# A change to a kernel

A Trainium2 kernel in raw Bass for eight cores. Each change is traced through the code before it is run; then its result is given, and at the end why.

## The inputs

From the reference program:

~~~python
kernel_name = 'mk_seq_postln_d1_jaxref_2048_a7640d'
def setup_inputs(seed: int = 0):
    np.random.seed(seed)
    _w = jnp.asarray
    def _L0_attn_setup():
        import jax, jax.numpy as jnp
        import numpy as np
        B, S, D, H = (2, 2048, 2048, 16)
        HD = D // H
        key = jax.random.key(seed)
        kx, kq, kk, kv, ko = jax.random.split(key, 5)
        scale = 1.0 / np.sqrt(D)
        return {'x': jax.random.normal(kx, (B, S, D), dtype=jnp.float32), 'wq': jax.random.normal(kq, (D, D), dtype=jnp.float32) * scale, 'wk': jax.random.normal(kk, (D, D), dtype=jnp.float32) * scale, 'wv': jax.random.normal(kv, (D, D), dtype=jnp.float32) * scale, 'wo': jax.random.normal(ko, (D, D), dtype=jnp.float32) * scale}
    _L0_attn_in = _L0_attn_setup()
    def _L0_ffn_setup():
        import jax, jax.numpy as jnp
        import numpy as np
        RANK = 64
        SCALING = 1.0 / RANK
        TEMPERATURE = 1.0
        key = jax.random.key(seed)
        k_x, k_a, k_b, k_w = jax.random.split(key, 4)
        B_, S, D = (4, 2048, 2048)
        E, R, O = (8, RANK, 2048)
        x = jax.random.normal(k_x, (B_, S, D), dtype=jnp.float32)
        A = jax.random.normal(k_a, (E, R, D), dtype=jnp.float32) * (1.0 / np.sqrt(D))
        Bw = jax.random.normal(k_b, (E, O, R), dtype=jnp.float32) * 0.02
        Wr = jax.random.normal(k_w, (E, D), dtype=jnp.float32) * (1.0 / np.sqrt(D))
        br = jnp.zeros((E,), dtype=jnp.float32)
        return {'x': x, 'A': A, 'B': Bw, 'Wr': Wr, 'br': br}
    _L0_ffn_in = _L0_ffn_setup()
    _d = {
        "L0_attn_x": _L0_attn_in["x"],
        "L0_attn_wq": _L0_attn_in["wq"],
        "L0_attn_wk": _L0_attn_in["wk"],
        "L0_attn_wv": _L0_attn_in["wv"],
        "L0_attn_wo": _L0_attn_in["wo"],
        "L0_ffn_A": _L0_ffn_in["A"],
        "L0_ffn_B": _L0_ffn_in["B"],
        "L0_ffn_Wr": _L0_ffn_in["Wr"],
        "L0_ffn_br": _L0_ffn_in["br"],
    }
    _x0 = _d["L0_attn_x"]
    _d["L0_attn_x"] = jax.random.normal(jax.random.fold_in(jax.random.key(seed), 1), (4, 4096, 2048), dtype=_x0.dtype)
    del _x0
    return _d
~~~

## The kernel

This version passes the check below. Lines that stand in the diff are not repeated here, as marked.

~~~python
import numpy as np
import ml_dtypes
import concourse.bass as bass
import concourse.mybir as mybir
from concourse.bass_utils import run_bass_kernel_spmd
F32 = mybir.dt.float32
BF16 = mybir.dt.bfloat16
AF = mybir.ActivationFunctionType
ALU = mybir.AluOpType
AX = mybir.AxisListType
D = 2048
S = 4096
NQ = 2048
H = 16
HD = 128
NE = 8
RK = 64
EPS = 1e-5
def dap(t, off, dims):
    return bass.AP(t, off, [list(d) for d in dims])
def build_nc():
    nc = bass.Bass("TRN2", target_bir_lowering=False)
    xch = nc.dram_tensor("xch", [8, 128, 8192], F32, kind="ExternalInput")
    xres = nc.dram_tensor("xres", [4, 128, 8192], F32, kind="ExternalInput")
    wh = nc.dram_tensor("wh", [H, 128, 6144], F32, kind="ExternalInput")
    woch = nc.dram_tensor("woch", [4, 128, 8192], F32, kind="ExternalInput")
    ATd = nc.dram_tensor("ATd", [128, 16 * NE * RK], F32, kind="ExternalInput")
    BTd = nc.dram_tensor("BTd", [128, 4 * D], F32, kind="ExternalInput")
    WrTd = nc.dram_tensor("WrTd", [128, 16 * NE], F32, kind="ExternalInput")
    brb = nc.dram_tensor("brb", [128, NE], F32, kind="ExternalInput")
    identd = nc.dram_tensor("identd", [128, 128], BF16, kind="ExternalInput")
    y = nc.dram_tensor("y", [NQ, D], F32, kind="ExternalOutput")
    xbf = nc.dram_tensor("xbf", [8, 4, 128, 2048], BF16)
    adram = nc.dram_tensor("adram", [H, 128, NQ], BF16)
    from contextlib import ExitStack
    ctx = ExitStack()
    e = ctx.enter_context
    big1 = e(nc.sbuf_tensor("big1", [128, 32768], BF16))
    big2 = e(nc.sbuf_tensor("big2", [128, 32768], BF16))
# ... lines 40 to 51 stand in the diff
    obuf = [big3[:, 24576 + i * 4096:24576 + (i + 1) * 4096].bitcast(F32) for i in range(2)]
    ost = [e(nc.sbuf_tensor(f"ost{i}", [128, 512], BF16)) for i in range(2)]
    negm = e(nc.sbuf_tensor("negm", [128, 12], F32))
    negM = e(nc.sbuf_tensor("negM", [128, 4], F32))
    lsum = e(nc.sbuf_tensor("lsum", [128, 12], F32))
# ... lines 57 to 64 stand in the diff
    lgts = e(nc.sbuf_tensor("lgts", [128, 16], F32))
    wrtb = e(nc.sbuf_tensor("wrtb", [128, 128], BF16))
    brs = e(nc.sbuf_tensor("brs", [128, NE], F32))
# ... lines 68 to 78 stand in the diff
    sLd, sLdG = sem("ld"), sem("ldg")
    sW0, sW = sem("w0"), [sem("wa"), sem("wb")]
    sX, sXS = [sem("x0"), sem("x1")], [sem("xs0"), sem("xs1")]
# ... lines 82 to 110 stand in the diff
    for i in range(8):
        c_item[("xr" if i % 2 else "wo", i // 2)] = (i % 3, 16 * (i // 3 + 1))
    def x1T_block(mc, qt):
        base = (mc % 4) * 2048 + qt * 128
        return B_[mc // 4][:, base:base + 128]
    def vch_router(qt):
        return 14 + 4 * qt + (7 if qt >= 8 else 0)
    def sch_router(qt):
        return 3 + qt + (1 if qt >= 8 else 0)
    with nc.Block() as block:
# ... lines 121 to 134 stand in the diff
            eng.dma_start(wrtb[:, :], WrTd.ap()[:, :]).then_inc(sLdG, 16)
            for p in range(2):
                eng.wait_ge(sXS[p], 64)
            for hp in range(1, H):
# ... lines 139 to 152 stand in the diff
                eng.dma_start(B_[i][:, 0:heads * 2048],
                              dap(adram, 4 * i * 128 * NQ, [[NQ, 128], [128 * NQ, heads], [1, NQ]])
                              ).then_inc(sB[i], 16)
            for i in range(8):
                slot, g = i % 3, i // 2
                if i == 0:
                    eng.wait_ge(sAV, NG - 4)
                elif i < 3:
                    eng.wait_ge(sAV, NG)
                elif (i - 3) % 2 == 0:
                    eng.wait_ge(sOP, 16 * ((i - 3) // 2 + 1))
                else:
                    eng.wait_ge(sR1, 16 * ((i - 3) // 2 + 1))
                eng.dma_start(C_[slot][:, :], (xres if i % 2 else woch).ap()[g, :, :]).then_inc(sC[slot], 16)
            eng.wait_ge(sOP, 64)
            eng.dma_start(C_[0][:, :], ATd.ap()[:, :]).then_inc(sWF, 16)
            eng.wait_ge(sR1, 64)
            eng.dma_start(C_[1][:, :], BTd.ap()[:, :]).then_inc(sBC, 16)
        @block.sync
        def _(eng):
            for i, (dst, src) in enumerate(((identb, identd), (brs, brb))):
# ... lines 174 to 217 stand in the diff
                    eng.wait_ge(sOUT, 16 * qt)
                eng.dma_start(y.ap()[qt * 128:(qt + 1) * 128, :], obuf[qt % 2]).then_inc(sOUT, 16)
# ... lines 220 to 250 stand in the diff
                    mm = eng.matmul(psS[:, (s % 2) * 1024 + j * 512:(s % 2) * 1024 + (j + 1) * 512],
                                    QB[h % 2][:, r * 128:(r + 1) * 128],
# ... lines 253 to 285 stand in the diff
                eng.wait_ge(sB[i], 16)
            for gq in range(64):
                g, qt, half = gq // 16, gq % 16, gq % 2
                if qt == 0:
                    eng.wait_ge(sC[c_item[("wo", g)][0]], c_item[("wo", g)][1])
                if gq > 1:
                    eng.wait_ge(sR1, gq - 1)
                for dc in range(16):
                    mm = eng.matmul(psD[:, half * 512:(half + 1) * 512],
                                    B_[dc // 4][:, (dc % 4) * 2048 + qt * 128:(dc % 4) * 2048 + (qt + 1) * 128],
# ... lines 296 to 304 stand in the diff
                    eng.wait_ge(sLdG, 16)
                    eng.wait_ge(sLd, 32)
                if qt > 1:
# ... lines 308 to 324 stand in the diff
                for oc in range(4):
                    yi = qt * 4 + oc
                    if yi > 1:
                        eng.wait_ge(sX2, yi - 1)
                    for pair in range(4):
                        mm = eng.matmul(psE[:, (yi % 2) * 512:(yi % 2 + 1) * 512],
                                        C_[2][:, pair * 2048 + qt * 128:pair * 2048 + (qt + 1) * 128],
                                        C_[1][:, pair * 2048 + oc * 512:pair * 2048 + (oc + 1) * 512],
                                        start=(pair == 0), stop=(pair == 3))
                    mm.then_inc(sYY, 1)
# ... lines 335 to 354 stand in the diff
                b = (R % 3) * 4
                eng.wait_ge(sN, R + 1)
                eng.activation(fch[:, b:b + 4], negm[:, b:b + 4], AF.Exp, scale=np.float32(-1.0),
# ... lines 358 to 386 stand in the diff
                eng.activation(X[:, :], src, AF.Square, accum_out=stcol[:, col:col + 1]).then_inc(sSQ, 1)
            def deviation(lo, b, s2, vch):
                eng.wait_ge(sVCH, vch)
                eng.activation(stcol[:, b + lo:b + lo + 8], stcol[:, s2 + lo:s2 + lo + 8], AF.Sqrt,
                               bias=np.float32(EPS)).then_inc(sSCH, 1)
            for qt in range(16):
                eng.wait_ge(sR1, 48 + qt + 1)
# ... lines 394 to 411 stand in the diff
                    deviation(0, 16, 48, vch_router(7) + 4 + 4)
            deviation(8, 16, 48, vch_router(15) + 4 + 4)
        @block.vector
        def _(eng):
            def maximum(s):
                R, c = s // 4, s % 4
                b = (R % 3) * 4
                eng.wait_ge(sS, s + 1)
                eng.reduce_max(negm[:, b + c:b + c + 1], psS[:, (s % 2) * 1024:(s % 2 + 1) * 1024],
                               axis=AX.X, negate=True).then_inc(sM, 1)
                if c == 3:
                    eng.wait_ge(sM, s + 1)
                    eng.tensor_reduce(negM[:, R % 3:R % 3 + 1], negm[:, b:b + 4], axis=AX.X,
                                      op=ALU.min).then_inc(sN, 1)
            def gains(R):
                b = (R % 3) * 4
                eng.wait_ge(sF, R + 1)
                eng.wait_ge(sE, 4 * R + 4)
                eng.tensor_mul(den[:, 0:4], fch[:, b:b + 4], lsum[:, b:b + 4]).then_inc(sDV, 1)
                eng.wait_ge(sDV, 3 * R + 1)
                eng.reduce_sum(den[:, 4:5], den[:, 0:4], axis=AX.X).then_inc(sDV, 1)
                eng.wait_ge(sDV, 3 * R + 2)
                eng.reciprocal(den[:, 5:6], den[:, 4:5]).then_inc(sDV, 1)
                eng.wait_ge(sDV, 3 * R + 3)
                eng.tensor_scalar(gch[:, b:b + 4], fch[:, b:b + 4], den[:, 5:6], None, ALU.mult).then_inc(sG, 1)
            def rescale(R, c):
# ... lines 438 to 446 stand in the diff
                    if c == 0:
                        gains(R)
                    elif c < 3:
                        rescale(R, 2 * c - 2)
                        rescale(R, 2 * c - 1)
# ... lines 452 to 457 stand in the diff
                eng.tensor_scalar(cols(a), cols(s1), float(1.0 / D), None, ALU.mult).then_inc(sVCH, 1)
                eng.tensor_scalar(cols(b), cols(s2), float(1.0 / D), None, ALU.mult).then_inc(sVCH, 1)
                eng.wait_ge(sVCH, vch + 2)
                eng.tensor_mul(cols(s1), cols(a), cols(a)).then_inc(sVCH, 1)
                eng.wait_ge(sVCH, vch + 3)
                eng.tensor_sub(cols(s2), cols(b), cols(s1)).then_inc(sVCH, 1)
                eng.wait_ge(sSCH, sch + 1)
                eng.reciprocal(cols(s1), cols(b)).then_inc(sVCH, 1)
                eng.wait_ge(sVCH, vch + 5)
                eng.tensor_mul(cols(b), cols(a), cols(s1)).then_inc(sVCH, 1)
                eng.wait_ge(sVCH, vch + 6)
                eng.tensor_scalar(cols(s2), cols(b), -1.0, None, ALU.mult).then_inc(sVCH, 1)
            for gq in range(64):
                g, qt, half = gq // 16, gq % 16, gq % 2
                sxr, cxr = c_item[("xr", g)]
                eng.wait_ge(sOP, gq + 1)
                if qt == 0:
                    eng.wait_ge(sC[sxr], cxr)
                eng.tensor_add(A_[qt][:, g * 512:(g + 1) * 512], psD[:, half * 512:(half + 1) * 512],
                               C_[sxr][:, qt * 512:(qt + 1) * 512]).then_inc(sR1, 1)
                if g == 3:
                    eng.wait_ge(sR1, 48 + qt + 1)
                    eng.reduce_sum(stcol[:, qt:qt + 1], A_[qt][:, :], axis=AX.X).then_inc(sST, 1)
                    if qt % 8 == 7:
                        eng.wait_ge(sST, qt + 1)
                        eng.wait_ge(sSQ, qt + 1)
                        ln_finalize(0, 16, 32, 48, qt - 7, 7 * (qt // 8), qt // 8)
            def write_y(qt, vch):
                eng.wait_ge(sVCH, vch)
                if qt > 1:
                    eng.wait_ge(sOUT, 16 * (qt - 1))
                eng.tensor_scalar(obuf[qt % 2], A_[qt][:, :], stcol[:, 32 + qt:33 + qt],
                                  stcol[:, 48 + qt:49 + qt], ALU.mult, ALU.add).then_inc(sN2, 1)
            for qt in range(16):
                eng.wait_ge(sVCH, 7 if qt < 8 else 14)
                eng.tensor_scalar(A_[qt][:, :], A_[qt][:, :], stcol[:, qt:qt + 1], stcol[:, 16 + qt:17 + qt],
                                  ALU.mult, ALU.add).then_inc(sN1, 1)
            for qt in range(16):
                hf, v0, s0 = qt % 2, vch_router(qt), sch_router(qt)
                lg8 = lgts[:, hf * 8:hf * 8 + 8]
                eng.wait_ge(sH, qt + 1)
                if qt == 0:
# ... lines 500 to 506 stand in the diff
                eng.reduce_max(smf[:, 16:17], lg8, axis=AX.X, negate=True).then_inc(sVCH, 1)
                eng.reduce_max(smf[:, 17:18], lg8, axis=AX.X).then_inc(sVCH, 1)
                eng.wait_ge(sSCH, s0)
                eng.reciprocal(smf[:, 19:20], smf[:, 18:19]).then_inc(sVCH, 1)
                eng.tensor_scalar(smf[:, 8:16], lg8, smf[:, 17:18], None, ALU.is_ge).then_inc(sVCH, 1)
                eng.wait_ge(sVCH, v0 + 4)
                eng.tensor_scalar(coefT[:, qt * 8:(qt + 1) * 8], smf[:, 8:16], smf[:, 19:20],
                                  None, ALU.mult).then_inc(sCO, 1)
                eng.wait_ge(sCO, qt + 1)
                if qt >= 2:
                    eng.wait_ge(sTXS, 4 * (qt - 1))
                for ex in range(NE):
                    ts = eng.tensor_scalar(mh[:, hf * 512 + ex * 64:hf * 512 + (ex + 1) * 64],
                                           psD[:, hf * 512 + ex * 64:hf * 512 + (ex + 1) * 64],
                                           coefT[:, qt * 8 + ex:qt * 8 + ex + 1], None, ALU.mult)
                ts.then_inc(sMK, 1)
                for oc in range(4):
                    yi = qt * 4 + oc
                    eng.wait_ge(sYY, yi + 1)
                    eng.scalar_tensor_tensor(A_[qt][:, oc * 512:(oc + 1) * 512],
                                             psE[:, (yi % 2) * 512:(yi % 2 + 1) * 512], 1.0 / 64.0,
                                             A_[qt][:, oc * 512:(oc + 1) * 512],
                                             ALU.mult, ALU.add).then_inc(sX2, 1)
                eng.wait_ge(sX2, 4 * (qt + 1))
                eng.reduce_sum(stcol[:, 32 + qt:33 + qt], A_[qt][:, :], axis=AX.X).then_inc(sST, 1)
                if qt == 7:
                    eng.wait_ge(sST, 24)
                    eng.wait_ge(sSQ, 24)
                    ln_finalize(32, 48, 0, 16, 0, v0 + 4, s0)
                if qt >= 8:
                    write_y(qt - 8, vch_router(8))
            eng.wait_ge(sST, 32)
            eng.wait_ge(sSQ, 32)
            ln_finalize(32, 48, 0, 16, 8, vch_router(15) + 4, sch_router(15))
            for qt in range(8, 16):
                write_y(qt, vch_router(15) + 4 + 7)
    ctx.close()
    return nc
_NC_CACHE = None
def _get_nc():
    global _NC_CACHE
    if _NC_CACHE is None:
        _NC_CACHE = build_nc()
    return _NC_CACHE
def columns(a, n):
    w = a.shape[1] // n
    return np.ascontiguousarray(a.reshape(16, 128, n, w).transpose(2, 1, 0, 3).reshape(n, 128, 16 * w))
def make_in_maps(L0_attn_x, L0_attn_wq, L0_attn_wk, L0_attn_wv, L0_attn_wo,
                 L0_ffn_A, L0_ffn_B, L0_ffn_Wr, L0_ffn_br):
    x = np.asarray(L0_attn_x, dtype=np.float32)
    per_head = [columns(np.asarray(w, np.float32).T, H) for w in (L0_attn_wk, L0_attn_wq, L0_attn_wv)]
    A = np.asarray(L0_ffn_A, np.float32).transpose(2, 0, 1).reshape(D, NE * RK)
    B = np.asarray(L0_ffn_B, np.float32).transpose(0, 2, 1).reshape(4, 128, D)
    shared = {
        "wh": np.ascontiguousarray(np.concatenate(per_head, axis=2)),
        "woch": columns(np.asarray(L0_attn_wo, np.float32).T, 4),
        "ATd": columns(A, 1)[0],
        "BTd": np.ascontiguousarray(B.transpose(1, 0, 2).reshape(128, 4 * D)),
        "WrTd": columns(np.asarray(L0_ffn_Wr, np.float32).T, 1)[0],
        "brb": np.ascontiguousarray(
            np.broadcast_to(np.asarray(L0_ffn_br, np.float32).reshape(1, NE), (128, NE))),
        "identd": np.eye(128, dtype=ml_dtypes.bfloat16),
    }
    in_maps = []
    for c in range(8):
        b, hf = c // 2, c % 2
        own = x[b, hf * NQ:(hf + 1) * NQ, :]
        oth = x[b, (1 - hf) * NQ:(2 - hf) * NQ, :]
        m = dict(shared)
        m["xch"] = columns(np.concatenate([own.T, oth.T], axis=1), 8)
        m["xres"] = columns(own, 4)
        in_maps.append(m)
    return in_maps
def kernel(**inputs):
    in_maps = make_in_maps(**inputs)
    nc = _get_nc()
    res = run_bass_kernel_spmd(nc, in_maps, core_ids=list(range(8)))
    out = np.empty((4, 4096, 2048), dtype=np.float32)
    for c in range(8):
        b, hf = c // 2, c % 2
        out[b, hf * NQ:(hf + 1) * NQ, :] = res.results[c]["y"]
    return out
~~~

## The check

Each version is built for the chip and then run in the instruction-level simulator with its race detector on. The run must end, and the outputs must be finite and agree with the reference within bounds. A version can fail by a data race, a semaphore race, a deadlock, NaN or inf, wrong values, a read of memory that it has not written, or a refusal by the build. The simulator fills memory that was never written with NaN and refuses most reads of bytes that still belong to an earlier tile. The race detector takes semaphore waits and drains, with what follows from them, as order. Queue order serves between TensorE's matmuls and transposes, except in the row-tile case below; on another engine it does not order a compute instruction's write after an earlier compute instruction's read, whatever the distance. It also counts as data races, when nothing orders them, two engines on one PSUM bank and 32-partition quadrant, reads included; two matmuls from different row tiles of one tiling mode into one bank and quadrant; and two Pool instructions in which different Q7 cores both read or both write the same 16 partitions, the cores being counted from each operand's start partition. A wait on an engine's compute instruction covers its earlier compute instructions. Most reads of SBUF or PSUM bytes last written under another tensor's name are refused, padding included.

## Change 1, to the kernel above

~~~diff
--- before.py
+++ after.py
@@ -40,12 +40,13 @@
     big3 = e(nc.sbuf_tensor("big3", [128, 32768], BF16))
     XB = [big1[:, i * 8192:(i + 1) * 8192] for i in range(2)]
     WB = [big1[:, 16384 + i * 6144:16384 + (i + 1) * 6144] for i in range(2)]
-    VT = big1[:, 28672:32768]
+    VT = [big1[:, 28672 + i * 512:28672 + (i + 1) * 512] for i in range(2)]
     PT = [big2[:, i * 16384:(i + 1) * 16384] for i in range(2)]
     KB = [big3[:, i * 10240:i * 10240 + 4096] for i in range(2)]
     VB = [big3[:, i * 10240 + 4096:i * 10240 + 8192] for i in range(2)]
     QB = [big3[:, i * 10240 + 8192:(i + 1) * 10240] for i in range(2)]
-    PB = [big3[:, 20480 + i * 4096:20480 + (i + 1) * 4096] for i in range(3)]
+    pb3 = e(nc.sbuf_tensor("pb3", [128, 4096], BF16))
+    PB = [big3[:, 20480 + i * 4096:20480 + (i + 1) * 4096] for i in range(3)] + [pb3[:, :]]
     A_ = [big2[:, i * 2048:(i + 1) * 2048] for i in range(16)]
     B_ = [big1[:, i * 8192:(i + 1) * 8192] for i in range(4)]
     C_ = [big3[:, i * 8192:(i + 1) * 8192] for i in range(3)]
@@ -57,8 +58,8 @@
     fch = e(nc.sbuf_tensor("fch", [128, 12], F32))
     gch = e(nc.sbuf_tensor("gch", [128, 12], F32))
     den = e(nc.sbuf_tensor("den", [128, 8], F32))
-    X = e(nc.sbuf_tensor("X", [128, 2048], BF16))
-    mh = e(nc.sbuf_tensor("mh", [128, 1024], BF16))
+    X = pb3[:, 0:2048]
+    mh = pb3[:, 2048:3072]
     coefT = e(nc.sbuf_tensor("coefT", [128, 128], F32))
     stcol = e(nc.sbuf_tensor("stcol", [128, 64], F32))
     smf = e(nc.sbuf_tensor("smf", [128, 32], F32))
@@ -68,11 +69,13 @@
     identb = e(nc.sbuf_tensor("identb", [128, 128], BF16))
     with nc.psum_tensor("psS", [128, 2048], F32) as psS, \
             nc.psum_tensor("psP", [128, 1024], F32) as psP, \
-            nc.psum_tensor("psO", [128, 1024], F32) as psO:
+            nc.psum_tensor("psO", [128, 512], F32) as psO, \
+            nc.psum_tensor("psQ", [128, 1024], BF16) as psQ:
         pass
-    psA = e(nc.psum_tensor("psA", [128, 1024], F32))
+    psA = e(nc.psum_tensor("psA", [128, 512], F32))
     psD = e(nc.psum_tensor("psD", [128, 1024], F32))
-    psT = e(nc.psum_tensor("psT", [128, 2048], BF16))
+    psT = e(nc.psum_tensor("psT", [128, 1024], BF16))
+    psX = e(nc.psum_tensor("psX", [128, 2048], BF16))
     psE = e(nc.psum_tensor("psE", [128, 1024], F32))
     def sem(name):
         return e(nc.semaphore("s_" + name))
@@ -82,29 +85,62 @@
     sPJ, sPE = sem("proj"), sem("projev")
     sS, sM, sE = sem("score"), sem("max"), sem("exp")
     sN, sF, sG, sDV, sRS = sem("negmax"), sem("factor"), sem("gain"), sem("den"), sem("scaled")
-    sT = [sem("pt%d" % j) for j in range(4)]
-    sV, sAV, sO = sem("vt"), sem("av"), sem("oev")
+    sTP, sTA, sTD = sem("turned"), sem("turnedA"), sem("turnedD")
+    sAV, sO = sem("av"), sem("oev")
     sOS = [sem("ost0"), sem("ost1")]
     sB = [sem("bl%d" % j) for j in range(4)]
     sC = [sem("c0"), sem("c1"), sem("c2")]
     sOP, sR1, sST, sSQ = sem("op"), sem("r1"), sem("st1"), sem("sq1")
     sVCH, sSCH, sN1 = sem("vch"), sem("sch"), sem("n1")
     sTX, sTXS = sem("tx"), sem("txes")
-    sTD = [sem("td%d" % qt) for qt in range(16)]
+    sXT, sXE = sem("x1t"), sem("x1te")
     sWF, sBC, sH, sLG, sCO, sMK = sem("wF"), sem("bc"), sem("h"), sem("lg"), sem("co"), sem("mk")
     sYY, sX2, sN2, sOUT = sem("yy"), sem("x2"), sem("n2"), sem("out")
     NSTEP = 64 * H
     NRB = 16 * H
     NG = 4 * H
-    LAG = 7
+    TLAG = 10
+    VLAG = TLAG + 17
+    TINY = float(2.0 ** -126)
+    jobs, job_no, bank_of, prev_user = [], {}, [], []
+    units = [[] for _ in range(H + 1)]
+    def add_job(item, bank):
+        p = len(jobs)
+        prev_user.append(max([q for q in range(max(0, p - 6), p) if bank_of[q] == bank], default=-1))
+        job_no[item] = p
+        jobs.append(item)
+        bank_of.append(bank)
+        return p
+    mm_jobs = 0
+    for hp in range(H):
+        for t in range(8):
+            for kind in (("K", "Q", "V") if t < 4 else ("K", "V")):
+                bank = mm_jobs % 2
+                mm_jobs += 1
+                back = (hp, t - 1) if t else (hp - 1, 7)
+                if kind == "V" and back[0] >= 0:
+                    q = add_job(("T",) + back, 1 - bank)
+                    p = add_job((kind, hp, t), bank)
+                    units[hp] += [(p, k) for k in range(8)] + [(q, 0)] + [(p, k) for k in range(8, 16)]
+                else:
+                    p = add_job((kind, hp, t), bank)
+                    units[hp] += [(p, k) for k in range(16)]
+    units[H] = [(add_job(("T", H - 1, 7), mm_jobs % 2), 0)]
+    def pass_of(p):
+        return jobs[p][1] + (jobs[p][0] == "T" and jobs[p][2] == 7)
+    def turn_units(s):
+        hp = s // 64 + 1
+        n = len(units[hp])
+        if hp == H:
+            return units[hp] if s % 64 == 6 else []
+        return [units[hp][u] for u in range(n) if u * 64 // n == s % 64]
+    def turn_jobs(s):
+        return [p for p, k in turn_units(s) if k == (15 if jobs[p][0] != "T" else 0)]
+    AV_FIRST = [0, 0, 3] + [6 + 2 * i for i in range(14)]
+    def evac_count(i):
+        return (3 * (i // 4) + i % 4, i // 4 + 1)
     def x_scratch(t):
         return dap(xbf, t * 128 * 8192, [[2048, 128], [128 * 2048, 4], [1, 2048]])
-    def job(i):
-        return (i // 3, i % 3) if i < 12 else (4 + (i - 12) // 2, 2 * ((i - 12) % 2))
-    def k_job(t):
-        return 3 * t if t < 4 else 12 + 2 * (t - 4)
-    def v_job(t):
-        return 3 * t + 2 if t < 4 else 13 + 2 * (t - 4)
     def x_count(hp, t):
         return 16 * (4 * hp + t // 2 + 1)
     c_item = {}
@@ -121,14 +157,14 @@
         @block.gpsimd
         def _(eng):
             def weights(hp):
-                eng.wait_ge(sPJ, 20 * (hp - 1))
+                eng.wait_ge(sPJ, job_no[("V", hp - 2, 7)] + 1)
                 eng.dma_start(WB[hp % 2][:, :], wh.ap()[hp, :, :]).then_inc(sW[hp % 2], 16)
             eng.dma_start(WB[0][:, 0:2048], wh.ap()[0, :, 0:2048]).then_inc(sW0, 16)
             eng.dma_start(XB[0][:, :], xch.ap()[0, :, :]).then_inc(sX[0], 16)
             eng.dma_start(WB[0][:, 2048:6144], wh.ap()[0, :, 2048:6144]).then_inc(sW[0], 16)
             eng.dma_start(XB[1][:, :], xch.ap()[1, :, :]).then_inc(sX[1], 16)
             for t in range(2, 8):
-                eng.wait_ge(sPJ, v_job(t - 2) + 1)
+                eng.wait_ge(sPJ, job_no[("V", 0, t - 2)] + 1)
                 eng.wait_ge(sXS[t % 2], 16 * (t // 2))
                 eng.dma_start(XB[t % 2][:, :], xch.ap()[t, :, :]).then_inc(sX[t % 2], 16)
             eng.dma_start(WB[1][:, :], wh.ap()[1, :, :]).then_inc(sW[1], 16)
@@ -139,14 +175,11 @@
                 for t in range(8):
                     if hp + 1 < H and t == 2:
                         weights(hp + 1)
-                    prev = 20 * hp + v_job(t - 2) if t >= 2 else 20 * (hp - 1) + v_job(t + 6)
-                    eng.wait_ge(sPJ, prev + 1)
+                    eng.wait_ge(sPJ, job_no[("V", hp, t - 2) if t >= 2 else ("V", hp - 1, t + 6)] + 1)
                     eng.dma_start(XB[t % 2].rearrange("p (n f) -> p n f", n=4), x_scratch(t)).then_inc(sX[t % 2], 16)
-            eng.wait_ge(sPJ, 20 * H)
+            eng.wait_ge(sPJ, len(jobs))
             for i in range(4):
                 heads = 4 if i < 3 else 3
-                if i == 3:
-                    eng.wait_ge(sV, 128 * H)
                 last = 4 * (4 * i + heads) - 1
                 eng.wait_ge(sOS[0], 16 * ((last - 1) // 2 + 1))
                 eng.wait_ge(sOS[1], 16 * (last // 2 + 1))
@@ -174,44 +207,13 @@
                 if i:
                     eng.wait_ge(sLd, 16 * i)
                 eng.dma_start(dst[:, :], src.ap()[:, :]).then_inc(sLd, 16)
-            def v_piece(hp, t):
-                if t == 0 and hp >= 1:
-                    eng.wait_ge(sV, 128 * hp)
-                if t == 0 and hp >= 2:
-                    eng.wait_ge(sAV, 4 * (hp - 1))
-                eng.wait_ge(sPE, 20 * hp + v_job(t) + 1)
-                eng.dma_start_transpose(
-                    VB[hp % 2][:, t * 512:(t + 1) * 512].rearrange("p (n d) -> p n d", n=4),
-                    VT[:, t * 512:(t + 1) * 512]).then_inc(sV, 16)
             for t in range(8):
                 eng.wait_ge(sX[t % 2], x_count(0, t))
                 eng.dma_start(x_scratch(t), XB[t % 2].rearrange("p (n f) -> p n f", n=4)).then_inc(sXS[t % 2], 16)
-                if t >= 1:
-                    v_piece(0, t - 1)
-            v_piece(0, 7)
-            for R in range(NRB):
-                G, j, h, rr = R // 4, R % 4, R // 16, R % 16
-                eng.wait_ge(sRS, 4 * (R + 1))
-                if G >= 2:
-                    eng.wait_ge(sAV, G - 1)
-                if R >= 4:
-                    eng.wait_ge(sT[j], 16 * G)
-                eng.dma_start_transpose(
-                    PT[G % 2].rearrange("p (k q) -> p k q", k=32)[:, :, j * 128:(j + 1) * 128],
-                    PB[R % 3][:, :]).then_inc(sT[j], 16)
-                if h + 1 < H and rr >= 8:
-                    v_piece(h + 1, rr - 8)
-                Gs = G - 2
-                if j == 2 and 0 <= Gs < NG - 4:
-                    eng.wait_ge(sO, Gs + 1)
-                    eng.dma_start(adram.ap()[Gs // 4, :, (Gs % 4) * 512:(Gs % 4 + 1) * 512],
-                                  ost[Gs % 2][:, :]).then_inc(sOS[Gs % 2], 16)
-            for qt in range(16):
-                eng.wait_ge(sN1, qt + 1)
-                for bq in range(4):
-                    eng.dma_start_transpose(
-                        B_[bq].rearrange("p (m q) -> p m q", m=4)[:, :, qt * 128:(qt + 1) * 128],
-                        A_[qt][:, bq * 512:(bq + 1) * 512]).then_inc(sTD[qt], 16)
+            for G in range(NG - 4):
+                eng.wait_ge(sO, G + 1)
+                eng.dma_start(adram.ap()[G // 4, :, (G % 4) * 512:(G % 4 + 1) * 512],
+                              ost[G % 2][:, :]).then_inc(sOS[G % 2], 16)
             for qt in range(16):
                 eng.wait_ge(sN2, qt + 1)
                 if qt:
@@ -220,31 +222,39 @@
             eng.wait_ge(sOUT, 16 * 16)
         @block.tensor
         def _(eng):
-            def project(hp, n):
-                i, k = n // 16, n % 16
-                t, m = job(i)
-                p = 20 * hp + i
+            def project(p, k):
+                kind, hp, t = jobs[p]
+                bank = psP[:, bank_of[p] * 512:(bank_of[p] + 1) * 512]
                 if k == 0:
-                    if i == 0:
-                        if hp == 0:
-                            eng.wait_ge(sW0, 16)
-                        else:
-                            eng.wait_ge(sW[hp % 2], 16 * (hp // 2 + 1))
-                    if hp == 0 and i == 1:
+                    if p == 0:
+                        eng.wait_ge(sW0, 16)
+                    if p == 1:
                         eng.wait_ge(sW[0], 16)
-                    if m == 0:
+                    if hp >= 1 and (kind, t) == ("K", 0):
+                        eng.wait_ge(sW[hp % 2], 16 * (hp // 2 + 1))
+                    if kind == "K":
                         eng.wait_ge(sX[t % 2], x_count(hp, t))
-                    if p >= 2:
-                        eng.wait_ge(sPE, p - 1)
-                mm = eng.matmul(psP[:, (p % 2) * 512:(p % 2 + 1) * 512],
-                                WB[hp % 2][:, m * 2048 + k * 128:m * 2048 + (k + 1) * 128],
+                    if kind == "T":
+                        if p == job_no[("T", 0, 0)]:
+                            eng.wait_ge(sLd, 16)
+                        eng.wait_ge(sPE, job_no[("V", hp, t)] + 1)
+                    if prev_user[p] >= 0:
+                        eng.wait_ge(sPE, prev_user[p] + 1)
+                if kind == "T":
+                    for j in range(4):
+                        mm = eng.transpose(bank.bitcast(BF16)[:, j * 128:(j + 1) * 128],
+                                           VT[t % 2][:, j * 128:(j + 1) * 128], identb[:, :])
+                    mm.then_inc(sPJ, 1)
+                    return
+                m = "KQV".index(kind)
+                mm = eng.matmul(bank, WB[hp % 2][:, m * 2048 + k * 128:m * 2048 + (k + 1) * 128],
                                 XB[t % 2][:, k * 512:(k + 1) * 512], start=(k == 0), stop=(k == 15))
                 if k == 15:
                     mm.then_inc(sPJ, 1)
             def scores(s):
                 h, r, c = s // 64, (s % 64) // 4, s % 4
                 if s % 64 == 0:
-                    eng.wait_ge(sPE, 20 * h + k_job(7) + 1)
+                    eng.wait_ge(sPE, job_no[("K", h, 7)] + 1)
                 if s >= 2:
                     eng.wait_ge(sE, s - 1)
                 for j in range(2):
@@ -253,33 +263,44 @@
                                     KB[h % 2][:, c * 1024 + j * 512:c * 1024 + (j + 1) * 512],
                                     start=True, stop=True)
                 mm.then_inc(sS, 1)
-            def values(u):
-                G, v = u // 16, u % 16
-                if v == 0:
-                    for j in range(4):
-                        eng.wait_ge(sT[j], 16 * (G + 1))
+            def turned(i):
+                R, c = i // 4, i % 4
+                eng.wait_ge(sRS, i + 1)
+                if i >= 1:
+                    acts, dves = evac_count(i - 1)
+                    eng.wait_ge(sTA, acts)
+                    eng.wait_ge(sTD, dves)
+                for w in range(8):
+                    mm = eng.transpose(psQ[:, w * 128:(w + 1) * 128],
+                                       PB[R % 4][:, c * 1024 + w * 128:c * 1024 + (w + 1) * 128], identb[:, :])
+                mm.then_inc(sTP, 1)
+            def values(G, first, last):
+                if first == 0:
+                    eng.wait_ge(sTA, 12 * (G + 1))
+                    eng.wait_ge(sTD, 4 * (G + 1))
                     if G % 4 == 0:
-                        eng.wait_ge(sV, 128 * (G // 4 + 1))
-                    if G >= 2:
-                        eng.wait_ge(sO, G - 1)
-                for kt in (2 * v, 2 * v + 1):
-                    mm = eng.matmul(psO[:, (G % 2) * 512:(G % 2 + 1) * 512],
+                        eng.wait_ge(sPE, job_no[("T", G // 4, 7)] + 1)
+                    if G >= 1:
+                        eng.wait_ge(sO, G)
+                for kt in range(first, last):
+                    mm = eng.matmul(psO[:, :],
                                     VB[(G // 4) % 2][:, kt * 128:(kt + 1) * 128],
                                     PT[G % 2][:, kt * 512:(kt + 1) * 512],
                                     start=(kt == 0), stop=(kt == 31))
-                if v == 15:
+                if last == 32:
                     mm.then_inc(sAV, 1)
-            for n in range(320):
-                project(0, n)
-            for s in range(NSTEP):
-                scores(s)
-                if s >= 16 + LAG:
-                    values(s - 16 - LAG)
-                if s // 64 + 1 < H:
-                    for n in range(5 * (s % 64), 5 * (s % 64) + 5):
-                        project(s // 64 + 1, n)
-            for u in range(NSTEP - 16 - LAG, NSTEP):
-                values(u)
+            for p, k in units[0]:
+                project(p, k)
+            for s in range(NSTEP + VLAG):
+                if s < NSTEP:
+                    scores(s)
+                    for p, k in turn_units(s):
+                        project(p, k)
+                u = s - VLAG
+                if u >= 0 and AV_FIRST[u % 16] < AV_FIRST[u % 16 + 1]:
+                    values(u // 16, AV_FIRST[u % 16], AV_FIRST[u % 16 + 1])
+                if 0 <= s - TLAG < NSTEP:
+                    turned(s - TLAG)
             eng.wait_ge(sO, NG)
             eng.wait_ge(sE, NSTEP)
             for i in range(4):
@@ -296,9 +317,20 @@
                                     C_[c_item[("wo", g)][0]][:, dc * 512:(dc + 1) * 512],
                                     start=(dc == 0), stop=(dc == 15))
                 mm.then_inc(sOP, 1)
+            def x1_turned(qt):
+                eng.wait_ge(sN1, qt + 1)
+                for half in range(2):
+                    if qt >= 1:
+                        eng.wait_ge(sXE, 2 * (qt - 1) + half + 1)
+                    for w in range(8):
+                        mc = 8 * half + w
+                        mm = eng.transpose(psX[:, half * 1024 + w * 128:half * 1024 + (w + 1) * 128],
+                                           A_[qt][:, mc * 128:(mc + 1) * 128], identb[:, :])
+                    mm.then_inc(sXT, 1)
+            x1_turned(0)
             for qt in range(16):
                 hf = qt % 2
-                eng.wait_ge(sTD[qt], 64)
+                eng.wait_ge(sXE, 2 * (qt + 1))
                 if qt == 0:
                     eng.wait_ge(sWF, 16)
                     eng.wait_ge(sBC, 16)
@@ -308,17 +340,20 @@
                     eng.wait_ge(sMK, qt - 1)
                     eng.wait_ge(sLG, qt - 1)
                 for mc in range(16):
-                    eng.matmul(psD[:, hf * 512:(hf + 1) * 512], x1T_block(mc, qt),
-                               C_[0][:, mc * 512:(mc + 1) * 512], start=(mc == 0), stop=(mc == 15))
-                    mm = eng.matmul(psA[:, hf * 512:hf * 512 + 8], x1T_block(mc, qt),
+                    mm = eng.matmul(psD[:, hf * 512:(hf + 1) * 512], x1T_block(mc, qt),
+                                    C_[0][:, mc * 512:(mc + 1) * 512], start=(mc == 0), stop=(mc == 15))
+                for mc in range(16):
+                    mm = eng.matmul(psA[:, hf * 8:hf * 8 + 8], x1T_block(mc, qt),
                                     wrtb[:, mc * 8:(mc + 1) * 8], start=(mc == 0), stop=(mc == 15))
                 mm.then_inc(sH, 1)
+                if qt < 15:
+                    x1_turned(qt + 1)
                 eng.wait_ge(sMK, qt + 1)
                 for blk in range(4):
                     n = 4 * qt + blk
                     if n >= 2:
                         eng.wait_ge(sTXS, n - 1)
-                    eng.transpose(psT[:, (n % 2) * 1024:(n % 2) * 1024 + 128],
+                    eng.transpose(psT[:, (n % 2) * 512:(n % 2) * 512 + 128],
                                   mh[:, hf * 512 + blk * 128:hf * 512 + (blk + 1) * 128],
                                   identb[:, :]).then_inc(sTX, 1)
                 eng.wait_ge(sTXS, 4 * (qt + 1))
@@ -335,20 +370,30 @@
         @block.scalar
         def _(eng):
             def evacuate(p):
-                hp, i = p // 20, p % 20
-                t, m = job(i)
-                dst = (KB[hp % 2], QB[hp % 2], VT)[m]
+                kind, hp, t = jobs[p]
+                bank = psP[:, bank_of[p] * 512:(bank_of[p] + 1) * 512]
                 eng.wait_ge(sPJ, p + 1)
-                if m == 2 and t == 0 and hp >= 1:
-                    eng.wait_ge(sV, 128 * hp)
-                eng.copy(dst[:, t * 512:(t + 1) * 512], psP[:, (p % 2) * 512:(p % 2 + 1) * 512]).then_inc(sPE, 1)
+                if kind == "T":
+                    eng.copy(VB[hp % 2][:, t * 512:(t + 1) * 512], bank.bitcast(BF16)[:, 0:512]).then_inc(sPE, 1)
+                elif kind == "V":
+                    eng.copy(VT[t % 2], bank).then_inc(sPE, 1)
+                else:
+                    dst = KB[hp % 2] if kind == "K" else QB[hp % 2]
+                    eng.copy(dst[:, t * 512:(t + 1) * 512], bank).then_inc(sPE, 1)
+            def place(i):
+                G, j, c = i // 16, (i // 4) % 4, i % 4
+                eng.wait_ge(sTP, i + 1)
+                if G >= 2:
+                    eng.wait_ge(sAV, G - 1)
+                eng.copy(PT[G % 2].bitcast(F32).rearrange("p (k q) -> p k q", k=32)[:, 8 * c:8 * c + 8, j * 64:(j + 1) * 64],
+                         psQ[:, :].bitcast(F32).rearrange("p (k q) -> p k q", k=8)).then_inc(sTA, 1)
             def exponent(s):
                 R, c = s // 4, s % 4
                 b = (R % 3) * 4
                 eng.wait_ge(sM, s + 1)
-                if c == 0 and R >= 3:
-                    eng.wait_ge(sT[(R - 3) % 4], 16 * ((R - 3) // 4 + 1))
-                eng.activation(PB[R % 3][:, c * 1024:(c + 1) * 1024], psS[:, (s % 2) * 1024:(s % 2 + 1) * 1024],
+                if c == 0 and R >= 4:
+                    eng.wait_ge(sTP, 4 * (R - 3))
+                eng.activation(PB[R % 4][:, c * 1024:(c + 1) * 1024], psS[:, (s % 2) * 1024:(s % 2 + 1) * 1024],
                                AF.Exp, bias=negm[:, b + c:b + c + 1],
                                accum_out=lsum[:, b + c:b + c + 1]).then_inc(sE, 1)
             def factors(R):
@@ -358,29 +403,29 @@
                                bias=negM[:, R % 3:R % 3 + 1]).then_inc(sF, 1)
             def output(G):
                 eng.wait_ge(sAV, G + 1)
-                src = psO[:, (G % 2) * 512:(G % 2 + 1) * 512]
+                src = psO[:, :]
                 if G >= NG - 4:
-                    if G == NG - 4:
-                        eng.wait_ge(sV, 128 * H)
                     eng.copy(B_[3][:, 6144 + (G % 4) * 512:6144 + (G % 4 + 1) * 512], src).then_inc(sO, 1)
                 else:
                     if G >= 2:
                         eng.wait_ge(sOS[G % 2], 16 * (G // 2))
                     eng.copy(ost[G % 2][:, :], src).then_inc(sO, 1)
-            for p in range(20):
-                evacuate(p)
-            for s in range(NSTEP):
-                exponent(s)
-                if s % 4 == 3:
-                    factors(s // 4)
-                if s // 64 + 1 < H:
-                    for i in range(20):
-                        if (16 * i + 15) // 5 == s % 64:
-                            evacuate(20 * (s // 64 + 1) + i)
-                if s >= 16 + LAG and (s - LAG) % 16 == 15:
-                    output((s - LAG) // 16 - 1)
-            for G in range((NSTEP - 1 - LAG) // 16 - 1 + ((NSTEP - 1 - LAG) % 16 == 15), NG):
-                output(G)
+            for p in range(len(jobs)):
+                if pass_of(p) == 0:
+                    evacuate(p)
+            for s in range(NSTEP + VLAG + 1):
+                i = s - 1 - TLAG
+                if 0 <= i < NSTEP and i % 4 != 0:
+                    place(i)
+                if s >= VLAG + 16 and (s - VLAG) % 16 == 0:
+                    output((s - VLAG) // 16 - 1)
+                if 1 <= s <= NSTEP:
+                    for p in turn_jobs(s - 1):
+                        evacuate(p)
+                if s < NSTEP:
+                    exponent(s)
+                    if s % 4 == 3:
+                        factors(s // 4)
             def square_sum(col, src, n):
                 if n:
                     eng.wait_ge(sSQ, n)
@@ -394,18 +439,28 @@
                 square_sum(16 + qt, A_[qt][:, :], qt)
                 if qt % 8 == 7:
                     deviation(qt - 7, 48, 16, 7 * (qt // 8) + 4)
+            def x1_place(qt):
+                for half in range(2):
+                    eng.wait_ge(sXT, 2 * qt + half + 1)
+                    eng.copy(big1[:, half * 16384:(half + 1) * 16384].rearrange("p (m q) -> p m q", m=8)
+                             [:, :, qt * 128:(qt + 1) * 128],
+                             psX[:, half * 1024:(half + 1) * 1024].rearrange("p (m q) -> p m q", m=8)
+                             ).then_inc(sXE, 1)
+            x1_place(0)
             for qt in range(16):
                 lg8 = lgts[:, (qt % 2) * 8:(qt % 2) * 8 + 8]
                 eng.wait_ge(sVCH, vch_router(qt) + 2)
                 eng.activation(smf[:, 0:8], lg8, AF.Exp, bias=smf[:, 16:17],
                                accum_out=smf[:, 18:19]).then_inc(sSCH, 1)
+                if qt < 15:
+                    x1_place(qt + 1)
                 for blk in range(4):
                     n = 4 * qt + blk
                     if n == 0:
                         eng.wait_ge(sR1, 48)
                     eng.wait_ge(sTX, n + 1)
                     eng.copy(C_[2][:, blk * 2048 + qt * 128:blk * 2048 + (qt + 1) * 128],
-                             psT[:, (n % 2) * 1024:(n % 2) * 1024 + 128]).then_inc(sTXS, 1)
+                             psT[:, (n % 2) * 512:(n % 2) * 512 + 128]).then_inc(sTXS, 1)
                 eng.wait_ge(sX2, 4 * (qt + 1))
                 square_sum(48 + qt, A_[qt][:, :], 16 + qt)
                 if qt == 7:
@@ -438,9 +493,19 @@
                 b = (R % 3) * 4
                 if c == 0:
                     eng.wait_ge(sG, R + 1)
-                p = PB[R % 3][:, c * 1024:(c + 1) * 1024]
-                eng.tensor_scalar(p, p, gch[:, b + c:b + c + 1], None, ALU.mult).then_inc(sRS, 1)
+                p = PB[R % 4][:, c * 1024:(c + 1) * 1024]
+                eng.tensor_scalar(p, p, gch[:, b + c:b + c + 1], TINY, ALU.mult, ALU.max).then_inc(sRS, 1)
+            def place(i):
+                G, j, c = i // 16, (i // 4) % 4, i % 4
+                eng.wait_ge(sTP, i + 1)
+                if G >= 2:
+                    eng.wait_ge(sAV, G - 1)
+                eng.tensor_copy(PT[G % 2].bitcast(F32).rearrange("p (k q) -> p k q", k=32)[:, 8 * c:8 * c + 8, j * 64:(j + 1) * 64],
+                                psQ[:, :].bitcast(F32).rearrange("p (k q) -> p k q", k=8)).then_inc(sTD, 1)
             for s in range(NSTEP):
+                i = s - 1 - TLAG
+                if i >= 0 and i % 4 == 0:
+                    place(i)
                 maximum(s)
                 R, c = s // 4 - 1, s % 4
                 if R >= 0:
@@ -452,6 +517,9 @@
             gains(NRB - 1)
             for c in range(4):
                 rescale(NRB - 1, c)
+            for i in range(NSTEP - 1 - TLAG, NSTEP):
+                if i % 4 == 0:
+                    place(i)
             def ln_finalize(s1, s2, a, b, lo, vch, sch):
                 def cols(base):
                     return stcol[:, base + lo:base + lo + 8]
@@ -500,7 +568,7 @@
                     eng.wait_ge(sLd, 32)
                 if qt >= 2:
                     eng.wait_ge(sSCH, sch_router(qt - 2))
-                eng.tensor_add(lg8, psA[:, hf * 512:hf * 512 + 8], brs[:, :]).then_inc(sLG, 1)
+                eng.tensor_add(lg8, psA[:, hf * 8:hf * 8 + 8], brs[:, :]).then_inc(sLG, 1)
                 if qt >= 1:
                     eng.wait_ge(sSCH, sch_router(qt - 1))
                 eng.wait_ge(sLG, qt + 1)
~~~

### Trace

1. Hunks in order.
- SBUF views: `VT` becomes two 512-column buffers in big1; `pb3` (128x4096 bf16) is added as a fourth `PB`.
- `X` and `mh` become views of `pb3`.
- PSUM: psO shrinks to one bank, psQ is new; psA and psT shrink, psX is new.
- Semaphores and job table: `sT`, `sV` and the `sTD` list go; `sTP`, `sTA`, `sTD`, `sXT`, `sXE` arrive. `add_job` mixes "T" jobs into psP.
- gpsimd: waits are re-based on `job_no`, and the `sV` wait goes.
- sync: all DMA transposes go.
- tensor: `project`, `turned`, `values`, `x1_turned`; psA is indexed `hf * 8`, psT `(n % 2) * 512`.
- scalar: `evacuate`, `place`, `output`, `x1_place`, the psT copy.
- vector: `TINY` with max, `place`, psA at `hf * 8`.

2. Space. SBUF per partition: three big tensors 196608, pb3 8192, ost 2048, giving 206848. The small ones are negm 48, negM 16, lsum 48, fch 48, gch 48, den 32, coefT 512, stcol 256, smf 128, lgts 64, wrtb 256, brs 32, identb 256: 1744. The total is 208592, under about 208 KiB. PSUM phase one: psS 4 + psP 2 + psO 1 + psQ 1 = 8 banks. Phase two: psA 1 + psD 2 + psT 1 + psX 2 + psE 2 = 8. Both fit.

3. psP jobs. hp 0: K0 bank 0, Q0 bank 1, V0 bank 0 (p = 0, 1, 2); t = 1: K p3 bank 1, Q p4 bank 0, T p5 bank 0, V p6 bank 1. The V units are split around T, so T finishes first and `sPJ` counts in p order. T waits `sPE` 3 (V0) and 5 (Q). The next K, p7 bank 0, has `prev_user` 5. At t >= 4, V has the V three jobs back as previous user, within the window of 6. VT[t % 2] is rewritten by V(t+2), whose evacuation waits for a later `sPJ` than T(t). Closed.

4. Can `project` stall PE against ACT? A pass with hp >= 1 has 328 units, 5 or 6 a step. T comes 9 units after the job that last used its bank, so at least one step later. ACT evacuates a step-(s-1) job in its step s, after `place(s-11)`, which needs `turned` from PE step s-1. The next K is 9 units after T, which gives the same spacing. No cycle.

5. Is VB overwritten too early? T(hp,0) is unit 89, step 17 of head hp-1. The last value group of head hp-2 starts at step 11 and reads kt 0 to 5 at steps 12 and 13; T(hp,0) replaces kt 0 to 3. T(hp,1), unit 138, step 26, replaces kt 4 to 7, read by step 14. T(hp,2), step 36, follows the group's end at step 26. The evacuation waits `sPJ`, which covers earlier PE reads. `values` waits `job_no[("T", G // 4, 7)] + 1`, and that job runs at step 7 against first use at 28. Closed.

6. Probability transposes. `turned(i)` is at PE step i+10 and waits `sRS` i+1 and the preceding place. For i = 5, `evac_count(4)` is (3, 2): places 1 to 3 on ACT, 0 and 4 on DVE. That is correct. `place(i)` runs at step i+11. For G >= 2 it waits `sAV` G-1; that values group ends at PE step 16G+10, before the place at 16G+11. The fp32 copy of bf16 pairs is protected from subnormal words by `TINY`. The layout k=32, 256 words per kt, block j*64, matches `kt * 512`.

7. The old `sT` wait also ordered lsum reuse. `exponent` for R now waits only for `turned` of R-4, yet lsum has three slots. Is `gains(R-3)` ordered? The wait `sM` s+1 is on a DVE maximum issued after `gains(R-3)`, and a wait covers earlier DVE instructions. Closed. PB[R % 4] is freed by `sTP` 4(R-3).

8. psO with one bank: `values(G)` starts at step 16G+28 and waits `sO` G. `output(G-1)` is at ACT step 16G+27, needing `sAV` G from PE step 16G+26. Last: ACT s = 1051 gives output(63), PE s = 1050 ends group 63. DVE's tail places 1016 and 1020 follow the loop's 1012. No hang.

9. Moved memory. `X` is first written after ACT has waited for `sTP` 1024 in `place(1023)`, so PB[3] is read out. `mh` is written after DVE waits on `sOP`, which covers the PE reads. B_[3] output columns are big1 30720 to 32768, clear of VT (28672 to 29696); the B_[3] load waits `len(jobs)`.

10. psX: each half is 1024 bf16 = 2 KiB, one bank, so ACT may read one half while PE writes the other. Reuse waits `sXE, 2 * (qt - 1) + half + 1`. `x1_place` writes big1 at mc*2048 + qt*128, which `x1T_block` reads. Sound.

11. psA: both halves now share one bank. Can PE write half 1 while DVE reads half 0? DVE's `tensor_add` precedes its `sMK` increment, and PE waits `sMK, qt + 1` in trip qt before the psA matmuls of trip qt+1. Ordered.

12. psT: both halves also share one bank now, since 1024 bf16 is 2 KiB. Slot 0 starts at byte 0, slot 1 at byte 1024. The PE lines are `if n >= 2: eng.wait_ge(sTXS, n - 1)` and the transpose `.then_inc(sTX, 1)`; ACT does `eng.wait_ge(sTX, n + 1)` and copies. In trip qt = 0, n = 0 and n = 1 have no `sTXS` wait. ACT's copy 0 is released by transpose 0, and nothing orders it with transpose 1. At n = 2 PE waits `sTXS` 1, so copy 0 is done but copy 1 is not. Generally transpose n and copy n-1 are unordered; the last pair is n = 63 with copy 62.

13. Does anything else separate them? The wait `sMK` precedes all four transposes, and `sTXS, 4 * (qt + 1)` follows them. ACT's `sR1` wait is met long before. So no. Each transpose writes all 128 partitions and each copy reads all 128, so every quadrant is shared. The Trainium skill's PSUM page says that two engines on one bank and quadrant collide even at disjoint columns, and that synchronisation must be by bank, not address. The old psT had 4 KiB, placing the two slots in separate banks; the unchanged wait depended on that.

14. Ranking. The attention restructuring closes in waits, counts and space. The psT halving leaves an unordered PE write and ACT read on one bank from n = 1 on, and it is the only fault found. It does not depend on a particular schedule, since no semaphore chain joins the two accesses. The forecast is that the race detector reports a PSUM bank conflict on psT in the expert phase.

Verdict before the run: it fails with a data race (chance of passing: 4 in 100).

### Result

The version failed with a data race.

~~~text
PsumBankConflict: PSUM bank conflict (core 0): Activation READ(psT) and the earlier PE WRITE(psT) both use PSUM bank 3, partitions 0-31, and nothing orders them: the earlier instruction is PE instruction #19010 and engine Activation is only synchronized with PE instructions through #19009.
Prior Instruction I-24690 :  PE Matmult out=[dt.bfloat16@psT_set+512:[[1024, 128], [1, 128]]] in=[dt.bfloat16@identb_set:[[128, 128], [1, 128]], dt.bfloat16@pb3_set+2176:[[4096, 128], [1, 128]]] start_tensor_calc=True stop_tensor_calc=True is_transpose=True tile_size=(128, 128) tile_position=(0, 0)  update:S[s_tx]++1
Current Instruction I-32192 : ACT TensorCopy out=[dt.bfloat16@big3_set+16384:[[32768, 128], [1, 128]]] in=[dt.bfloat16@psT_set:[[1024, 128], [1, 128]]]  update:S[s_txes]++1
~~~

## Trying a fix

Step 12 found this fault. PE #19010, writing psT+512 from pb3+2176, is transpose 1; the Activation READ of psT at offset 0 is copy 0, synchronized only through #19009, transpose 0. The repair here orders transpose n after copy n-1. PSUM is full, so the wait supplies it.

~~~diff
--- before.py
+++ after.py
@@ -352,6 +352,6 @@
                 for blk in range(4):
                     n = 4 * qt + blk
-                    if n >= 2:
-                        eng.wait_ge(sTXS, n - 1)
+                    if n >= 1:
+                        eng.wait_ge(sTXS, n)
                     eng.transpose(psT[:, (n % 2) * 512:(n % 2) * 512 + 128],
                                   mh[:, hf * 512 + blk * 128:hf * 512 + (blk + 1) * 128],
~~~

Transpose n now waits for n copies, and copy n still waits for transpose n, so the two engines alternate on bank 3. Copy n-1 needs no later transpose, and x1_turned precedes the four transposes, so no cycle forms. At n = 4*qt the count is already met. psA is ordered by sMK, and psX and psE keep their halves in separate banks. The remaining risk is a hidden fault in a later trip or wrong values. Chance of passing: 92 in 100.

The patched version passed the check.

The pass confirms the new wait: transpose n follows copy n-1, as the single bank requires, and nothing else in change 1 was reported. It was one simulated run, not a run on the chip, and tested no hunk alone. The patch cures the fault and keeps the change whole. It gives up the overlap of transpose n with copy n-1. Another place to mend would be psT's layout, with its slots in two banks, but that needs a bank freed elsewhere, since all eight are taken.

## Why change 1 failed

Rule: the Trainium skill's PSUM page says two engines must not touch one bank and 32-partition quadrant together, even at different columns. Before the change, the same waits were enough because psT held 2048 elements with slots at `(n % 2) * 1024`, in separate banks. A run on the chip could be harmed: the page measured `PSUM_COLLISION`, status 1004, with wrong reads, for a TensorE write beside a ScalarE read when the two overlap.

The trace in hindsight. Steps 12 and 13 decided it and reached the reported pair: transpose 1 with copy 0.

Step 12 is false in one place: "Generally transpose n and copy n-1 are unordered". For n = 4, 8, ..., 60, `eng.wait_ge(sTXS, 4 * (qt + 1))` in the previous trip already covers copy n-1. Three pairs in each of 16 trips are unordered, 48 in all; n = 63 with copy 62 is one.

Step 5's "that job runs at step 7" does not hold for the last head: `units[H]` is issued where `s % 64 == 6`, so 6. The margin to step 28 stays. Step 5 is also off by one in "starts at step 11": `AV_FIRST` begins `0, 0`, so no `values` call is made there, and the group's first matmuls come at step 12, as step 8's 16G+28 gives; its conclusion stands.

The failing run stopped in the expert phase and settled nothing about its later lines; the patched version ran to the end and passed, which bears out step 14's "the only fault found".

To carry over. When a change shrinks a double-buffered PSUM tensor, recompute in bytes which bank each slot falls in: where two engines work on the two slots, waits that only protect slot reuse rely on the slots being in separate banks or separate 32-partition quadrants.
